# A change to a kernel

A Trainium2 kernel in raw Bass for eight cores. Each change is traced through the code before it is run; then its result is given, and at the end why.

## The inputs

From the reference program:

~~~python
kernel_name = 'mk_seq_postln_d1_jaxref_1024_aa1f2e'
def setup_inputs(seed: int = 0):
    np.random.seed(seed)
    _w = jnp.asarray
    def _L0_attn_setup():
        import jax, jax.numpy as jnp
        import numpy as np
        B, T, D = (8, 2048, 1024)
        K_SIZE = 1024
        key = jax.random.key(seed)
        ks = jax.random.split(key, 4)
        s = 0.02
        return {'minibatch': jax.random.normal(ks[0], (B, T, D), dtype=jnp.float32), 'Wq': jax.random.normal(ks[1], (D, K_SIZE), dtype=jnp.float32) * s, 'bq': jnp.zeros((K_SIZE,), dtype=jnp.float32), 'Wk': jax.random.normal(ks[2], (D, K_SIZE), dtype=jnp.float32) * s, 'bk': jnp.zeros((K_SIZE,), dtype=jnp.float32), 'Wv': jax.random.normal(ks[3], (D, D), dtype=jnp.float32) * s, 'bv': jnp.zeros((D,), dtype=jnp.float32)}
    _L0_attn_in = _L0_attn_setup()
    def _L0_ffn_setup():
        import jax, jax.numpy as jnp
        import numpy as np
        D_MODEL = 1024
        M = 64
        INNER = 16
        key = jax.random.key(seed)
        ks = jax.random.split(key, 9)
        def init(k, shape, fan_in):
            bound = 1.0 / np.sqrt(fan_in)
            return jax.random.uniform(k, shape, jnp.float32, -bound, bound)
        x = jax.random.normal(ks[0], (16, 4096, D_MODEL), dtype=jnp.float32)
        Win = init(ks[1], (D_MODEL, M), D_MODEL)
        bin_ = init(ks[2], (M,), D_MODEL)
        W1 = init(ks[3], (M, INNER), 1)
        b1 = init(ks[4], (M, INNER), 1)
        W2 = init(ks[5], (M, INNER), INNER)
        b2 = init(ks[6], (M,), INNER)
        Wout = init(ks[7], (M, D_MODEL), M)
        bout = init(ks[8], (D_MODEL,), M)
        return {'x': x, 'Win': Win, 'bin_': bin_, 'W1': W1, 'b1': b1, 'W2': W2, 'b2': b2, 'Wout': Wout, 'bout': bout}
    _L0_ffn_in = _L0_ffn_setup()
    _d = {
        "L0_attn_minibatch": _L0_attn_in["minibatch"],
        "L0_attn_Wq": _L0_attn_in["Wq"],
        "L0_attn_bq": _L0_attn_in["bq"],
        "L0_attn_Wk": _L0_attn_in["Wk"],
        "L0_attn_bk": _L0_attn_in["bk"],
        "L0_attn_Wv": _L0_attn_in["Wv"],
        "L0_attn_bv": _L0_attn_in["bv"],
        "L0_ffn_Win": _L0_ffn_in["Win"],
        "L0_ffn_bin_": _L0_ffn_in["bin_"],
        "L0_ffn_W1": _L0_ffn_in["W1"],
        "L0_ffn_b1": _L0_ffn_in["b1"],
        "L0_ffn_W2": _L0_ffn_in["W2"],
        "L0_ffn_b2": _L0_ffn_in["b2"],
        "L0_ffn_Wout": _L0_ffn_in["Wout"],
        "L0_ffn_bout": _L0_ffn_in["bout"],
    }
    _x0 = _d["L0_attn_minibatch"]
    _d["L0_attn_minibatch"] = jax.random.normal(jax.random.fold_in(jax.random.key(seed), 1), (8, 2048, 1024), dtype=_x0.dtype)
    del _x0
    return _d
~~~

## The kernel

This version passes the check below.

~~~python
import numpy as np
import concourse.bass as bass
import concourse.mybir as mybir
from concourse.bass_utils import run_bass_kernel_spmd
from contextlib import ExitStack
F32 = mybir.dt.float32
BF16 = mybir.dt.bfloat16
AF = mybir.ActivationFunctionType
ALU = mybir.AluOpType
AX = mybir.AxisListType
T, D = 2048, 1024
NT, NDC = 16, 8
M, INNER = 64, 16
NXS = 8
VS = D + M
CW = [T - 128 * jc for jc in range(NT)]
COFF = [sum(CW[:jc]) for jc in range(NT)]
PTOT = sum(CW)
NCH = [2 if w > 1024 else 1 for w in CW]
CH0 = [sum(NCH[:jc]) for jc in range(NT)]
LATE = 12
BANK6, BANK7 = 6 * 512, 7 * 512
def chunk(jc, c):
    return COFF[jc] + 1024 * c, min(1024, CW[jc] - 1024 * c)
def big_slots():
    slot, n = {}, 0
    for s in range(LATE):
        for c in range(NCH[s]):
            slot["s", s, c] = n % 3
            n += 1
        slot["k", 4 + s] = n % 3
        n += 1
        if s >= 1:
            slot["r", s - 1] = n % 3
            n += 1
        if s >= 3:
            slot["o", s - 3] = n % 3
            n += 1
    for s in range(LATE, NT + 1):
        if s < NT:
            slot["s", s, 0] = 2
        slot["r", s - 1] = s % 2
        slot["o", s - 3] = 2
    slot["o", 14], slot["o", 15] = 1, 2
    return slot
SLOT = big_slots()
BASE = [0, 1024, 2048]
def build_nc(debug=False):
    nc = bass.Bass("TRN2", target_bir_lowering=False)
    def din(name, shape):
        return nc.dram_tensor(name, shape, F32, kind="ExternalInput").ap()
    x_h = din("x", [T, D])
    xt_h = din("xt", [D, T])
    wqT_h = din("wqT", [D, D])
    wkT_h = din("wkT", [D, D])
    wv_h = din("wv", [D, D])
    wvT_h = din("wvT", [D, D])
    bq_h = din("bqT", [128, 8])
    bk_h = din("bkT", [128, 8])
    bv_h = din("bvT", [128, 8])
    bvb_h = din("bvb", [128, D])
    win_h = din("win", [D, M])
    bin_h = din("bin2", [128, 1])
    w1c_h = din("w1c", [128, 8])
    b1c_h = din("b1c", [128, 8])
    w2d_h = din("w2d", [128, 8 * M])
    b2c_h = din("b2c", [M, 1])
    wout_h = din("wout", [M, D])
    boutr_h = din("boutr", [1, D])
    mask_h = din("mask", [128, 128])
    ident_h = din("ident", [128, 128])
    z_h = nc.dram_tensor("z", [T, D], F32, kind="ExternalOutput").ap()
    left, right, sems = ExitStack(), ExitStack(), ExitStack()
    def sbl(name, shape, dtype):
        return left.enter_context(nc.sbuf_tensor(name + "_sb", shape, dtype, side="left"))
    def sem(name):
        return sems.enter_context(nc.semaphore(name))
    ps = left.enter_context(nc.psum_tensor("ps", [128, 4096], F32))
    xT = sbl("xT", [128, NDC * T], BF16)
    Kp = sbl("Kp", [128, NDC * T], BF16)
    V = sbl("V", [128, NT * VS], BF16)
    P = sbl("P", [128, PTOT], BF16)
    B = sbl("B", [128, NDC * D], BF16)
    bvb = sbl("bvb", [128, D], BF16)
    mask = sbl("mask", [128, 128], BF16)
    ident = sbl("ident", [128, 128], BF16)
    onesm = sbl("onesm", [128, 128], BF16)
    winc = sbl("winc", [128, NDC * M], BF16)
    winc2 = sbl("winc2", [128, NDC * M], BF16)
    WU = sbl("WU", [128, NDC * 65], BF16)
    w2d = sbl("w2d", [128, 8 * M], BF16)
    wout = sbl("wout", [M + 1, D], BF16)
    w1c = sbl("w1c", [128, 8], F32)
    b1c = sbl("b1c", [128, 8], F32)
    b1x = sbl("b1x", [128, 8], F32)
    bin2 = sbl("bin2", [128, 1], F32)
    b2c = sbl("b2c", [M, 1], F32)
    bq = sbl("bq", [128, 8], BF16)
    bk = sbl("bk", [128, 8], BF16)
    bv = sbl("bv", [128, 8], BF16)
    bvw = sbl("bvw", [128, M], F32)
    w_s = sbl("w_s", [128, 8], F32)
    qk_s = sbl("qk_s", [128, 1], F32)
    c_s = sbl("c_s", [128, 16], F32)
    eps = sbl("eps", [128, 1], F32)
    nm0 = sbl("nm0", [128, 16], F32)
    nm1 = sbl("nm1", [128, 16], F32)
    nmr = sbl("nmr", [128, 16], F32)
    eb = sbl("eb", [128, 32], F32)
    S_s = sbl("S_s", [128, 32], F32)
    f0 = sbl("f0", [128, 16], F32)
    St = sbl("St", [128, 16], F32)
    R1 = sbl("R1", [128, 16], F32)
    R0 = sbl("R0", [128, 16], F32)
    ysum = sbl("ysum", [128, 32], F32)
    nmean = sbl("nmean", [128, 32], F32)
    ssq = sbl("ssq", [128, 32], F32)
    lnv = sbl("lnv", [128, 32], F32)
    rstd = sbl("rstd", [128, 32], F32)
    sb2 = sbl("sb2", [128, 2 * 128], BF16)
    gTs = sbl("gTs", [M + 1, 2 * 128], BF16)
    r1 = ExitStack()
    wv = r1.enter_context(nc.sbuf_tensor("wv_sb", [128, NDC * D], BF16, side="right"))
    wkT = r1.enter_context(nc.sbuf_tensor("wkT_sb", [128, NDC * D], BF16, side="right"))
    wqT = r1.enter_context(nc.sbuf_tensor("wqT_sb", [128, NDC * D], BF16, side="right"))
    wvf = Kp[:, :].bitcast(F32)
    x0f = P[:, 0:8192].bitcast(F32)
    wvT = P[:, 8192:16384]
    bvrep = P[:, 16384:17408]
    bkrep = Kp[:, 0:D]
    winf = B[:, 0:2 * NDC * M].bitcast(F32)
    sWv = [sem(f"sWv{k}") for k in range(8)]
    sX0 = [sem(f"sX0_{k}") for k in range(8)]
    sX1 = [sem(f"sX1_{k}") for k in range(4)]
    sX2, sX3, sWk, sWq, sBv, sWvT = sem("sX2"), sem("sX3"), sem("sWk"), sem("sWq"), sem("sBv"), sem("sWvT")
    sCst, sFfn, sFb, sWin, sZst = sem("sCst"), sem("sFfn"), sem("sFb"), sem("sWin"), sem("sZst")
    sXs = [sem(f"sXs{k}") for k in range(NXS)]
    pV, pCs, pB, pW, pU, pK, pVw = (sem("pV"), sem("pCs"), sem("pB"), sem("pW"), sem("pU"),
                                    sem("pK"), sem("pVw"))
    pS, pSp, pR, pT, pG, pO = sem("pS"), sem("pSp"), sem("pR"), sem("pT"), sem("pG"), sem("pO")
    vX0, vV, vRep, vWc, vWu, vU, vVw, vSet, vOne = (
        sem("vX0"), sem("vV"), sem("vRep"), sem("vWc"), sem("vWu"), sem("vU"), sem("vVw"),
        sem("vSet"), sem("vOne"))
    vB1 = sem("vB1")
    vMax, vMin, vEb, vSum, vRc, vR0, vSc = (sem("vMax"), sem("vMin"), sem("vEb"), sem("vSum"),
                                            sem("vRc"), sem("vR0"), sem("vSc"))
    vY, vNm, vS, vG, vZp, vNm2, vZ = (sem("vY"), sem("vNm"), sem("vS"), sem("vG"), sem("vZp"),
                                      sem("vNm2"), sem("vZ"))
    aWv, aB, aK, aEx, aF0, aSq, aLn, aRs, aH, aSq2, aLn2, aRs2 = (
        sem("aWv"), sem("aB"), sem("aK"), sem("aEx"), sem("aF0"), sem("aSq"), sem("aLn"),
        sem("aRs"), sem("aH"), sem("aSq2"), sem("aLn2"), sem("aRs2"))
    emptied = {}
    def pair(k):
        return ps[:, k * 1024:(k + 1) * 1024]
    csum = ps[:, BANK6:BANK6 + 64]
    bvwp = ps[:, BANK6 + 64:BANK6 + 128]
    wp, up, qkp = BANK6 + 128, BANK6 + 136, BANK6 + 144
    VWP = (2 * 1024, 2 * 1024 + 512, BANK6 + 256)
    VWT = ((0, 7), (7, 7), (14, 2))
    with nc.Block() as block:
        xT3 = xT[:, :].rearrange("p (c t) -> p c t", c=NDC)
        xt3 = xt_h.rearrange("(c p) t -> p c t", p=128)
        V3 = V[:, :].rearrange("p (t v) -> p t v", t=NT)
        WU3 = WU[:, :].rearrange("p (c m) -> p c m", c=NDC)
        @block.gpsimd
        def _(g):
            g.wait_ge(sX0[5], 16)
            g.dma_start(out=bvb[:, :], in_=bvb_h).then_inc(sBv, 16)
            for k in range(4):
                g.dma_start(out=xT3[:, 2 * k:2 * k + 2, 512:1024],
                            in_=xt3[:, 2 * k:2 * k + 2, 512:1024]).then_inc(sX1[k], 16)
            g.dma_start(out=xT3[:, :, 1024:1536], in_=xt3[:, :, 1024:1536]).then_inc(sX2, 16)
            g.dma_start(out=xT3[:, :, 1536:2048], in_=xt3[:, :, 1536:2048]).then_inc(sX3, 16)
            g.dma_start(out=bq[:, :], in_=bq_h).then_inc(sCst, 16)
            g.dma_start(out=bk[:, :], in_=bk_h).then_inc(sCst, 16)
            g.dma_start(out=bv[:, :], in_=bv_h).then_inc(sCst, 16)
            g.dma_start(out=wkT[:, :].rearrange("p (c o) -> p c o", c=NDC),
                        in_=wkT_h.rearrange("(c p) o -> p c o", p=128)).then_inc(sWk, 16)
            g.dma_start(out=wqT[:, :].rearrange("p (c o) -> p c o", c=NDC),
                        in_=wqT_h.rearrange("(c p) o -> p c o", p=128)).then_inc(sWq, 16)
            g.dma_start(out=wvT.rearrange("p (c o) -> p c o", c=NDC),
                        in_=wvT_h.rearrange("(c p) o -> p c o", p=128)).then_inc(sWvT, 16)
            g.dma_start(out=mask[:, :], in_=mask_h).then_inc(sFfn, 16)
            g.dma_start(out=ident[:, :], in_=ident_h).then_inc(sFfn, 16)
            g.dma_start(out=w2d[:, :], in_=w2d_h).then_inc(sFfn, 16)
            g.dma_start(out=wout[0:M, :], in_=wout_h).then_inc(sFfn, 16)
            g.dma_start(out=wout[M:M + 1, :], in_=boutr_h).then_inc(sFfn, 16)
        @block.tensor
        def _(t):
            def vmm(tt, vt, kc, k):
                return t.matmul(ps[:, k * 1024 + vt * 512:k * 1024 + vt * 512 + 512],
                                xT[:, kc * T + tt * 128:kc * T + tt * 128 + 128],
                                wv[:, kc * D + vt * 512:kc * D + vt * 512 + 512],
                                start=(kc == 0), stop=(kc == 7))
            for kc in range(6):
                t.wait_ge(vX0, kc + 1)
                t.wait_ge(aWv, kc + 1)
                for tt in range(4):
                    for vt in range(2):
                        vmm(tt, vt, kc, tt)
            t.wait_ge(vX0, 8)
            t.wait_ge(aWv, 8)
            for tt in range(4):
                for vt in range(2):
                    for kc in (6, 7):
                        ins = vmm(tt, vt, kc, tt)
                ins.then_inc(pV, 1)
            for h in range(2):
                for kc in range(NDC):
                    if h == 0 and kc % 2 == 0:
                        t.wait_ge(sX1[kc // 2], 16)
                    for tt in (4 + 2 * h, 5 + 2 * h):
                        if kc == 0:
                            t.wait_ge(vV, tt - 4 + 1)
                        for vt in range(2):
                            ins = vmm(tt, vt, kc, tt - 4)
                        if kc == 7:
                            ins.then_inc(pV, 1)
            for tt in range(8, 16):
                if tt == 8:
                    t.wait_ge(sX2, 16)
                if tt == 12:
                    t.wait_ge(sX3, 16)
                k = (tt - 8) % 3
                t.wait_ge(vV, 4 + k + 1 if tt < 11 else tt - 3 + 1)
                for vt in range(2):
                    for kc in range(NDC):
                        ins = vmm(tt, vt, kc, k)
                ins.then_inc(pV, 1)
                if tt == 9:
                    t.wait_ge(vV, 8)
                    t.wait_ge(vOne, 2)
                    t.wait_ge(sWin, 16)
                    for kc in range(NDC):
                        ins = t.matmul(csum, onesm[:, :], winc2[:, kc * M:(kc + 1) * M],
                                       start=(kc == 0), stop=(kc == 7))
                    ins.then_inc(pCs, 1)
            t.wait_ge(sWk, 16)
            t.wait_ge(sWq, 16)
            t.wait_ge(sCst, 48)
            t.wait_ge(vWc, 1)
            for dc in range(NDC):
                k = (8 + dc) % 3
                if dc < 3:
                    t.wait_ge(vV, 14 + dc)
                else:
                    t.wait_ge(aB, dc - 2)
                for h in range(2):
                    for kc in range(NDC):
                        o = k * 1024 + h * 512
                        ins = t.matmul(ps[:, o:o + 512],
                                       wkT[:, kc * D + dc * 128:kc * D + dc * 128 + 128],
                                       wqT[:, kc * D + h * 512:kc * D + h * 512 + 512],
                                       start=(kc == 0), stop=(kc == 7))
                ins.then_inc(pB, 1)
                for kc in range(NDC):
                    t.matmul(ps[:, wp + dc:wp + dc + 1],
                             wqT[:, kc * D + dc * 128:kc * D + dc * 128 + 128],
                             bk[:, kc:kc + 1], start=(kc == 0), stop=(kc == 7))
                for kc in range(NDC):
                    t.matmul(ps[:, up + dc:up + dc + 1],
                             wkT[:, kc * D + dc * 128:kc * D + dc * 128 + 128],
                             bq[:, kc:kc + 1], start=(kc == 0), stop=(kc == 7))
            t.wait_ge(vRep, 2)
            for kc in range(NDC):
                t.matmul(ps[:, qkp:qkp + 1], bkrep[:, kc * 128:(kc + 1) * 128],
                         bq[:, kc:kc + 1], start=(kc == 0), stop=(kc == 7))
            t.wait_ge(vWc, 2)
            for kc in range(NDC):
                ins = t.matmul(bvwp, bvrep[:, kc * 128:(kc + 1) * 128],
                               winc[:, kc * M:(kc + 1) * M], start=(kc == 0), stop=(kc == 7))
            ins.then_inc(pW, 1)
            t.wait_ge(sWvT, 16)
            for dc in range(NDC):
                for kc in range(NDC):
                    ins = t.matmul(ps[:, BANK7 + dc * M:BANK7 + (dc + 1) * M],
                                   wvT[:, kc * D + dc * 128:kc * D + dc * 128 + 128],
                                   winc[:, kc * M:(kc + 1) * M], start=(kc == 0), stop=(kc == 7))
            ins.then_inc(pU, 1)
            for u in range(4):
                k = (1, 2, 0, 1)[u]
                if u == 0:
                    t.wait_ge(aB, 8)
                if u == 3:
                    t.wait_ge(aK, 2)
                for h in range(2):
                    oc = 2 * u + h
                    for kc in range(NDC):
                        ins = t.matmul(ps[:, k * 1024 + h * 512:k * 1024 + h * 512 + 512],
                                       B[:, kc * D + oc * 128:kc * D + oc * 128 + 128],
                                       xT[:, kc * T:kc * T + 512],
                                       start=(kc == 0), stop=(kc == 7))
                ins.then_inc(pK, 1)
            t.wait_ge(vU, 2)
            t.wait_ge(aK, 4)
            t.wait_ge(vWu, 4)
            for n in range(3):
                t0, nt = VWT[n]
                for tt in range(t0, t0 + nt):
                    o = VWP[n] + (tt - t0) * 65
                    for kc in range(NDC):
                        ins = t.matmul(ps[:, o:o + 65],
                                       xT[:, kc * T + tt * 128:kc * T + tt * 128 + 128],
                                       WU[:, kc * 65:kc * 65 + 65],
                                       start=(kc == 0), stop=(kc == 7))
                ins.then_inc(pVw, 1)
        emptied[0] = (aK, 6)
        emptied[1] = (aK, 8)
        emptied[2] = (vVw, 4)
        @block.vector
        def _(v):
            v.memset(onesm[:, :], -1.0 / D).then_inc(vOne, 1)
            v.memset(eps[:, :], 1e-5).then_inc(vSet, 1)
            v.memset(gTs[M:M + 1, :], 1.0).then_inc(vSet, 1)
            for kc in range(NDC):
                v.wait_ge(sX0[kc], 16)
                v.tensor_copy(xT3[:, kc, 0:512], x0f[:, kc * 512:(kc + 1) * 512]).then_inc(vX0, 1)
            v.wait_ge(sBv, 16)
            def vevac(tt, k):
                v.wait_ge(pV, tt + 1)
                v.tensor_tensor(V3[:, tt, 0:D], pair(k), bvb[:, :], ALU.add).then_inc(vV, 1)
            for tt in range(4):
                vevac(tt, tt)
            v.wait_ge(sWin, 16)
            v.tensor_copy(winc2[:, :], winf).then_inc(vOne, 1)
            for tt in range(4, 8):
                vevac(tt, tt - 4)
            for tt in range(8, 16):
                vevac(tt, (tt - 8) % 3)
                if tt == 10:
                    v.wait_ge(pCs, 1)
                    v.tensor_tensor(winc[:, :].rearrange("p (c m) -> p c m", c=NDC),
                                    winf.rearrange("p (c m) -> p c m", c=NDC),
                                    csum.unsqueeze(1).to_broadcast([128, NDC, M]),
                                    ALU.add).then_inc(vWc, 1)
                    v.wait_ge(vWc, 1)
                    v.tensor_scalar(winc2[:, :], winc[:, :], 2.0, None, ALU.mult).then_inc(vWc, 1)
            v.wait_ge(sFb, 64)
            v.scalar_tensor_tensor(b1x[:, :], w1c[:, :], bin2[:, 0:1], b1c[:, :],
                                   ALU.mult, ALU.add).then_inc(vB1, 1)
            v.wait_ge(sCst, 48)
            v.tensor_copy(bkrep.rearrange("p (c m) -> p c m", c=NDC),
                          bk[:, :].unsqueeze(2).to_broadcast([128, NDC, 128])).then_inc(vRep, 1)
            v.tensor_copy(bvrep.rearrange("p (c m) -> p c m", c=NDC),
                          bv[:, :].unsqueeze(2).to_broadcast([128, NDC, 128])).then_inc(vRep, 1)
            v.wait_ge(pW, 1)
            v.tensor_copy(w_s[:, :], ps[:, wp:wp + 8]).then_inc(vWu, 1)
            v.tensor_copy(WU3[:, :, 64:65], ps[:, up:up + 8].unsqueeze(2)).then_inc(vWu, 1)
            v.tensor_copy(qk_s[:, :], ps[:, qkp:qkp + 1]).then_inc(vWu, 1)
            v.tensor_copy(bvw[:, :], bvwp).then_inc(vWu, 1)
            v.wait_ge(pU, 1)
            v.tensor_copy(WU3[:, :, 0:M],
                          ps[:, BANK7:BANK7 + 512].rearrange("p (c m) -> p c m", c=NDC)
                          ).then_inc(vU, 2)
            v.wait_ge(vWu, 4)
            for n in range(3):
                t0, nt = VWT[n]
                src = ps[:, VWP[n]:VWP[n] + nt * 65].rearrange("p (t m) -> p t m", t=nt)
                v.wait_ge(pVw, n + 1)
                v.tensor_scalar(c_s[:, t0:t0 + nt].unsqueeze(2), src[:, :, 64:65], qk_s[:, 0:1],
                                None, ALU.add).then_inc(vVw, 1)
                v.tensor_tensor(V3[:, t0:t0 + nt, D:VS], src[:, :, 0:M],
                                bvw[:, :].unsqueeze(1).to_broadcast([128, nt, M]),
                                ALU.add).then_inc(vVw, 1)
        def k_evac(a, n, k):
            nt, u = n // 4, n % 4
            a.wait_ge(pK, n + 1)
            for h in range(2):
                oc = 2 * u + h
                a.activation(Kp[:, oc * T + nt * 512:oc * T + nt * 512 + 512],
                             ps[:, k * 1024 + h * 512:k * 1024 + h * 512 + 512],
                             AF.Identity, bias=w_s[:, oc:oc + 1], scale=1.0).then_inc(aK, 1)
        @block.scalar
        def _(a):
            for kc in range(NDC):
                a.wait_ge(sWv[kc], 16)
                a.activation(wv[:, kc * D:(kc + 1) * D], wvf[:, kc * D:(kc + 1) * D],
                             AF.Identity).then_inc(aWv, 1)
            for dc in range(NDC):
                a.wait_ge(pB, dc + 1)
                a.activation(B[:, dc * D:(dc + 1) * D], pair((8 + dc) % 3),
                             AF.Identity).then_inc(aB, 1)
            a.wait_ge(vWu, 1)
            for u in range(4):
                k_evac(a, u, (1, 2, 0, 1)[u])
        @block.sync
        def _(s):
            for kc in range(NDC):
                s.dma_start(out=wvf[:, kc * D:(kc + 1) * D],
                            in_=wv_h[kc * 128:(kc + 1) * 128, :]).then_inc(sWv[kc], 16)
                s.dma_start(out=x0f[:, kc * 512:(kc + 1) * 512],
                            in_=xt_h[kc * 128:(kc + 1) * 128, 0:512]).then_inc(sX0[kc], 16)
            s.dma_start(out=winf.rearrange("p (c m) -> p c m", c=NDC),
                        in_=win_h.rearrange("(c p) m -> p c m", p=128)).then_inc(sWin, 16)
            s.dma_start(out=w1c[:, :], in_=w1c_h).then_inc(sFb, 16)
            s.dma_start(out=b1c[:, :], in_=b1c_h).then_inc(sFb, 16)
            s.dma_start(out=bin2[:, :], in_=bin_h).then_inc(sFb, 16)
            s.dma_start(out=b2c[:, :], in_=b2c_h).then_inc(sFb, 16)
        r1.close()
        def sbr(name, shape, dtype):
            return right.enter_context(nc.sbuf_tensor(name + "_sb", shape, dtype, side="right"))
        xs = sbr("xs", [128, NXS * D], F32)
        HT = sbr("HT", [128, 2 * D], BF16)
        junk = sbr("junk", [128, D], BF16)
        def xsl(it):
            return xs[:, (it % NXS) * D:(it % NXS + 1) * D]
        sp_ps = ps[:, BANK6:BANK6 + M]
        st_ps = ps[:, BANK7:BANK7 + 128]
        def sb_tok(it):
            return sb2[:, (it % 2) * 128:(it % 2 + 1) * 128]
        g_ps = ps[0:M, BANK7 + 128:BANK7 + 256]
        @block.tensor
        def _(t):
            def into(k, done):
                t.wait_ge(*emptied[k])
                emptied[k] = done
            def score(jc, c):
                off, w = chunk(jc, c)
                i0 = jc * 128 + 1024 * c
                k = SLOT["s", jc, c]
                into(k, (aEx, CH0[jc] + c + 1))
                if c == 0 and jc % 4 == 0:
                    t.wait_ge(aK, 2 * jc + 8)
                for s0 in range(0, w, 512):
                    sw = min(512, w - s0)
                    diag = c == 0 and s0 == 0
                    for kc in range(NDC):
                        ins = t.matmul(ps[:, BASE[k] + s0:BASE[k] + s0 + sw],
                                       Kp[:, kc * T + jc * 128:kc * T + jc * 128 + 128],
                                       xT[:, kc * T + i0 + s0:kc * T + i0 + s0 + sw],
                                       start=(kc == 0), stop=(kc == 7 and not diag))
                    if diag:
                        ins = t.matmul(ps[:, BASE[k]:BASE[k] + 128], ident[:, :], mask[:, :],
                                       start=False, stop=True)
                ins.then_inc(pS, 1)
            def kprime(n):
                nt, u = n // 4, n % 4
                k = SLOT["k", n]
                into(k, (aK, 2 * n + 2))
                for h in range(2):
                    oc = 2 * u + h
                    for kc in range(NDC):
                        ins = t.matmul(ps[:, k * 1024 + h * 512:k * 1024 + h * 512 + 512],
                                       B[:, kc * D + oc * 128:kc * D + oc * 128 + 128],
                                       xT[:, kc * T + nt * 512:kc * T + nt * 512 + 512],
                                       start=(kc == 0), stop=(kc == 7))
                ins.then_inc(pK, 1)
            def read_s(it):
                if it == 0:
                    t.wait_ge(vVw, 6)
                else:
                    t.wait_ge(vS, it)
                for kc in range(NDC):
                    t.matmul(sp_ps, xT[:, kc * T + it * 128:kc * T + it * 128 + 128],
                             winc2[:, kc * M:(kc + 1) * M], start=(kc == 0), stop=False)
                for jc in range(it + 1):
                    o = COFF[jc] + (it - jc) * 128
                    ins = t.matmul(sp_ps, P[:, o:o + 128], V[:, jc * VS + D:(jc + 1) * VS],
                                   start=False, stop=(jc == it))
                ins.then_inc(pSp, 1)
            def read_v(it, vt, lo, hi):
                k = SLOT["r", it]
                if vt == 0 and lo == 0:
                    t.wait_ge(vSc, CH0[it] + NCH[it])
                    into(k, (vY, it + 1))
                for jc in range(lo, hi):
                    o = COFF[jc] + (it - jc) * 128
                    ins = t.matmul(ps[:, k * 1024 + vt * 512:k * 1024 + vt * 512 + 512],
                                   P[:, o:o + 128],
                                   V[:, jc * VS + vt * 512:jc * VS + vt * 512 + 512],
                                   start=(jc == 0), stop=(jc == it))
                if vt == 1 and hi == it + 1:
                    ins.then_inc(pR, 1)
            def ffn_t(it):
                t.wait_ge(vS, it + 1)
                t.matmul(st_ps, sb_tok(it), ident[:, :], start=True, stop=True).then_inc(pT, 1)
            def ffn_g(it):
                t.wait_ge(aH, 8 * it + 8)
                for k in range(8):
                    ins = t.matmul(g_ps, w2d[:, k * M:(k + 1) * M],
                                   HT[:, (it % 2) * D + k * 128:(it % 2) * D + (k + 1) * 128],
                                   start=(k == 0), stop=(k == 7))
                ins.then_inc(pG, 1)
            def ffn_o(it):
                k = SLOT["o", it]
                t.wait_ge(vG, it + 1)
                into(k, (vZp, it + 1))
                for vt in range(2):
                    ins = t.matmul(ps[:, k * 1024 + vt * 512:k * 1024 + vt * 512 + 512],
                                   gTs[:, (it % 2) * 128:(it % 2 + 1) * 128],
                                   wout[:, vt * 512:(vt + 1) * 512], start=True, stop=True)
                ins.then_inc(pO, 1)
            t.wait_ge(sFfn, 16 * 5)
            t.wait_ge(vSet, 2)
            for s in range(NT):
                if s < LATE:
                    for c in range(NCH[s]):
                        score(s, c)
                    kprime(4 + s)
                if s >= 1:
                    read_v(s - 1, 0, 0, s)
                if s >= LATE:
                    score(s, 0)
                if s >= 3:
                    ffn_g(s - 3)
                if s >= 1:
                    read_v(s - 1, 1, 0, s)
                    read_s(s - 1)
                if s >= 3:
                    ffn_o(s - 3)
                if s >= 2:
                    ffn_t(s - 2)
            read_v(15, 0, 0, 16)
            ffn_g(13)
            read_v(15, 1, 0, 8)
            ffn_o(13)
            ffn_t(14)
            read_v(15, 1, 8, 16)
            read_s(15)
            ffn_g(14)
            ffn_o(14)
            ffn_t(15)
            ffn_g(15)
            ffn_o(15)
        @block.vector
        def _(v):
            def smax(jc, c):
                off, w = chunk(jc, c)
                n = CH0[jc] + c
                b = BASE[SLOT["s", jc, c]]
                v.wait_ge(pS, n + 1)
                dst = (nm0, nm1)[c]
                v.tensor_reduce(dst[:, jc:jc + 1], ps[:, b:b + w],
                                AX.X, ALU.max, negate=True).then_inc(vMax, 1)
                if c == 1:
                    v.wait_ge(vMax, n + 1)
                    v.tensor_tensor(nmr[:, jc:jc + 1], nm0[:, jc:jc + 1], nm1[:, jc:jc + 1],
                                    ALU.min).then_inc(vMin, 1)
                    v.wait_ge(vMin, jc + 1)
                    src = nmr
                else:
                    v.wait_ge(vMax, n + 1)
                    src = nm0
                if jc == 0 and c == 0:
                    v.wait_ge(vVw, 6)
                v.scalar_tensor_tensor(eb[:, 2 * jc + c:2 * jc + c + 1], src[:, jc:jc + 1],
                                       c_s[:, jc:jc + 1], c_s[:, jc:jc + 1],
                                       ALU.subtract, ALU.add).then_inc(vEb, 1)
            def scale(jc):
                if NCH[jc] == 2:
                    v.wait_ge(aF0, jc + 1)
                    v.wait_ge(aEx, CH0[jc] + 2)
                    v.scalar_tensor_tensor(St[:, jc:jc + 1], S_s[:, 2 * jc:2 * jc + 1],
                                           f0[:, jc:jc + 1], S_s[:, 2 * jc + 1:2 * jc + 2],
                                           ALU.mult, ALU.add).then_inc(vSum, 1)
                    v.wait_ge(vSum, jc + 1)
                    v.reciprocal(R1[:, jc:jc + 1], St[:, jc:jc + 1]).then_inc(vRc, 1)
                    v.wait_ge(vRc, jc + 1)
                    v.tensor_tensor(R0[:, jc:jc + 1], R1[:, jc:jc + 1], f0[:, jc:jc + 1],
                                    ALU.mult).then_inc(vR0, 1)
                    off, w = chunk(jc, 1)
                    v.tensor_scalar(P[:, off:off + w], P[:, off:off + w], R1[:, jc:jc + 1],
                                    1.0 / 32.0, ALU.mult, ALU.mult).then_inc(vSc, 1)
                    v.wait_ge(vR0, jc + 1)
                    off, w = chunk(jc, 0)
                    v.tensor_scalar(P[:, off:off + w], P[:, off:off + w], R0[:, jc:jc + 1],
                                    1.0 / 32.0, ALU.mult, ALU.mult).then_inc(vSc, 1)
                else:
                    v.wait_ge(aEx, CH0[jc] + 1)
                    v.reciprocal(R1[:, jc:jc + 1], S_s[:, 2 * jc:2 * jc + 1]).then_inc(vRc, 1)
                    v.wait_ge(vRc, jc + 1)
                    off, w = chunk(jc, 0)
                    v.tensor_scalar(P[:, off:off + w], P[:, off:off + w], R1[:, jc:jc + 1],
                                    1.0 / 32.0, ALU.mult, ALU.mult).then_inc(vSc, 1)
            def resid(it):
                v.wait_ge(sXs[it % NXS], 16 * (it // NXS + 1))
                v.wait_ge(pR, it + 1)
                v.scalar_tensor_tensor(xsl(it), xsl(it), 2.0, pair(SLOT["r", it]),
                                       ALU.mult, ALU.add,
                                       accum_out=ysum[:, it:it + 1]).then_inc(vY, 1)
                v.wait_ge(vY, it + 1)
                v.tensor_scalar(nmean[:, it:it + 1], ysum[:, it:it + 1], -1.0 / D, None,
                                ALU.mult).then_inc(vNm, 1)
            def sev(it):
                v.wait_ge(aRs, it + 1)
                v.wait_ge(pSp, it + 1)
                if it >= 2:
                    v.wait_ge(pT, it - 1)
                v.tensor_scalar(sb_tok(it).rearrange("p (h m) -> p h m", h=2),
                                sp_ps.unsqueeze(1).to_broadcast([128, 2, M]),
                                rstd[:, it:it + 1], None, ALU.mult).then_inc(vS, 1)
            def gev(it):
                v.wait_ge(pG, it + 1)
                if it >= 2:
                    v.wait_ge(pO, it - 1)
                v.tensor_scalar(gTs[0:M, (it % 2) * 128:(it % 2) * 128 + 128], g_ps,
                                b2c[:, 0:1], None, ALU.add).then_inc(vG, 1)
            def zpre(it):
                v.wait_ge(pO, it + 1)
                v.scalar_tensor_tensor(xsl(it), xsl(it), rstd[:, it:it + 1],
                                       pair(SLOT["o", it]), ALU.mult, ALU.add,
                                       accum_out=ysum[:, 16 + it:17 + it]).then_inc(vZp, 1)
                v.wait_ge(vZp, it + 1)
                v.tensor_scalar(nmean[:, 16 + it:17 + it], ysum[:, 16 + it:17 + it], -1.0 / D,
                                None, ALU.mult).then_inc(vNm2, 1)
            def norm2(it):
                v.wait_ge(aRs2, it + 1)
                v.tensor_scalar(xsl(it), xsl(it), nmean[:, 16 + it:17 + it],
                                rstd[:, 16 + it:17 + it], ALU.add, ALU.mult).then_inc(vZ, 1)
            for s in range(NT):
                if s >= 2:
                    resid(s - 2)
                if s >= 4:
                    zpre(s - 4)
                smax(s, 0)
                if s >= 2:
                    sev(s - 2)
                if NCH[s] == 2:
                    smax(s, 1)
                if s >= 4:
                    norm2(s - 4)
                scale(s)
                if s >= 3:
                    gev(s - 3)
            resid(14)
            zpre(12)
            sev(14)
            norm2(12)
            gev(13)
            zpre(13)
            resid(15)
            gev(14)
            zpre(14)
            sev(15)
            norm2(13)
            norm2(14)
            gev(15)
            zpre(15)
            norm2(15)
        @block.scalar
        def _(a):
            def sexp(jc, c):
                off, w = chunk(jc, c)
                n = CH0[jc] + c
                b = BASE[SLOT["s", jc, c]]
                a.wait_ge(vEb, n + 1)
                a.activation(P[:, off:off + w], ps[:, b:b + w], AF.Exp,
                             bias=eb[:, 2 * jc + c:2 * jc + c + 1], scale=1.0,
                             accum_out=S_s[:, 2 * jc + c:2 * jc + c + 1]).then_inc(aEx, 1)
                if c == 1:
                    a.activation(f0[:, jc:jc + 1], nm0[:, jc:jc + 1], AF.Exp,
                                 bias=nmr[:, jc:jc + 1], scale=-1.0).then_inc(aF0, 1)
            def stat1(it):
                a.wait_ge(vNm, it + 1)
                if it >= 1:
                    a.wait_ge(aSq, it)
                a.activation(junk[:, :], xsl(it), AF.Square, bias=nmean[:, it:it + 1],
                             scale=1.0, accum_out=ssq[:, it:it + 1]).then_inc(aSq, 1)
                a.wait_ge(aSq, it + 1)
                a.activation(lnv[:, it:it + 1], ssq[:, it:it + 1], AF.Ln,
                             bias=eps[:, 0:1], scale=1.0 / D).then_inc(aLn, 1)
                a.wait_ge(aLn, it + 1)
                a.activation(rstd[:, it:it + 1], lnv[:, it:it + 1], AF.Exp,
                             scale=-0.5).then_inc(aRs, 1)
            def stat2(it):
                a.wait_ge(vNm2, it + 1)
                if it >= 1:
                    a.wait_ge(aSq2, it)
                a.activation(junk[:, :], xsl(it), AF.Square, bias=nmean[:, 16 + it:17 + it],
                             scale=1.0, accum_out=ssq[:, 16 + it:17 + it]).then_inc(aSq2, 1)
                a.wait_ge(aSq2, it + 1)
                a.activation(lnv[:, 16 + it:17 + it], ssq[:, 16 + it:17 + it], AF.Ln,
                             bias=eps[:, 0:1], scale=1.0 / D).then_inc(aLn2, 1)
                a.wait_ge(aLn2, it + 1)
                a.activation(rstd[:, 16 + it:17 + it], lnv[:, 16 + it:17 + it], AF.Exp,
                             scale=-0.5).then_inc(aRs2, 1)
            def relu(it):
                a.wait_ge(pT, it + 1)
                if it >= 2:
                    a.wait_ge(pG, it - 1)
                for k in range(8):
                    a.activation(HT[:, (it % 2) * D + k * 128:(it % 2) * D + (k + 1) * 128],
                                 st_ps, AF.Relu, bias=b1x[:, k:k + 1],
                                 scale=w1c[:, k:k + 1]).then_inc(aH, 1)
            a.wait_ge(vSet, 1)
            a.wait_ge(vB1, 1)
            for s in range(NT):
                if s >= 3:
                    relu(s - 3)
                if s >= 2:
                    stat1(s - 2)
                sexp(s, 0)
                if s >= 4:
                    stat2(s - 4)
                if NCH[s] == 2:
                    sexp(s, 1)
                if s < LATE:
                    k_evac(a, 4 + s, SLOT["k", 4 + s])
            relu(13)
            stat1(14)
            stat2(12)
            relu(14)
            stat2(13)
            stat1(15)
            stat2(14)
            relu(15)
            stat2(15)
        @block.sync
        def _(s):
            s.wait_ge(pU, 1)
            for it in range(NXS):
                s.dma_start(out=xsl(it), in_=x_h[it * 128:(it + 1) * 128, :]
                            ).then_inc(sXs[it], 16)
            for it in range(NT):
                s.wait_ge(vZ, it + 1)
                s.dma_start(out=z_h[it * 128:(it + 1) * 128, :], in_=xsl(it)).then_inc(sZst, 16)
                if it + NXS < NT:
                    s.wait_ge(sZst, 16 * (it + 1))
                    s.dma_start(out=xsl(it + NXS),
                                in_=x_h[(it + NXS) * 128:(it + NXS + 1) * 128, :]
                                ).then_inc(sXs[it % NXS], 16)
            s.wait_ge(sZst, 16 * NT)
    right.close()
    left.close()
    sems.close()
    return nc
def _host_layout(inputs):
    f32 = np.float32
    def get(name):
        return np.asarray(inputs[name], dtype=f32)
    def by_half(a):
        return a.reshape(M, 8, 2).transpose(2, 0, 1).reshape(128, 8)
    w2d = np.zeros((2, M, 8, M), dtype=f32)
    rows = np.arange(M)
    w2 = by_half(get("L0_ffn_W2")).reshape(2, M, 8)
    for hh in range(2):
        w2d[hh, rows, :, rows] = w2[hh]
    at = np.arange(128)
    d = {
        "wqT": get("L0_attn_Wq").T,
        "wkT": get("L0_attn_Wk").T,
        "wv": get("L0_attn_Wv"),
        "wvT": get("L0_attn_Wv").T,
        "bqT": get("L0_attn_bq").reshape(8, 128).T,
        "bkT": get("L0_attn_bk").reshape(8, 128).T,
        "bvT": get("L0_attn_bv").reshape(8, 128).T,
        "bvb": np.broadcast_to(get("L0_attn_bv")[None, :], (128, D)),
        "win": get("L0_ffn_Win"),
        "bin2": np.tile(get("L0_ffn_bin_").reshape(M, 1), (2, 1)),
        "w1c": by_half(get("L0_ffn_W1")),
        "b1c": by_half(get("L0_ffn_b1")),
        "w2d": w2d.reshape(128, 8 * M),
        "b2c": get("L0_ffn_b2").reshape(M, 1),
        "wout": get("L0_ffn_Wout"),
        "boutr": get("L0_ffn_bout").reshape(1, D),
        "mask": np.where(at[None, :] >= at[:, None], f32(0.0), f32(-1e30)),
        "ident": np.eye(128, dtype=f32),
    }
    return {k: np.ascontiguousarray(a) for k, a in d.items()}
def kernel(**inputs):
    xfull = np.ascontiguousarray(np.asarray(inputs["L0_attn_minibatch"], dtype=np.float32))
    shared = _host_layout(inputs)
    nc = build_nc()
    in_maps = []
    for b in range(8):
        m = dict(shared)
        m["x"] = np.ascontiguousarray(xfull[b])
        m["xt"] = np.ascontiguousarray(xfull[b].T)
        in_maps.append(m)
    res = run_bass_kernel_spmd(nc, in_maps, core_ids=list(range(8)))
    return np.stack([np.asarray(r["z"], dtype=np.float32) for r in res.results], axis=0)
~~~

## The check

Each version is built for the chip and then run in the instruction-level simulator with its race detector on. The run must end, and the outputs must be finite and agree with the reference within bounds. A version can fail by a data race, a semaphore race, a deadlock, NaN or inf, wrong values, a read of memory that it has not written, or a refusal by the build. The simulator fills memory that was never written with NaN and refuses most reads of bytes that still belong to an earlier tile. The race detector takes semaphore waits and drains, with what follows from them, as order. Queue order serves between TensorE's matmuls and transposes, except in the row-tile case below; on another engine it does not order a compute instruction's write after an earlier compute instruction's read, whatever the distance. It also counts as data races, when nothing orders them, two engines on one PSUM bank and 32-partition quadrant, reads included; two matmuls from different row tiles of one tiling mode into one bank and quadrant; and two Pool instructions in which different Q7 cores both read or both write the same 16 partitions, the cores being counted from each operand's start partition. A wait on an engine's compute instruction covers its earlier compute instructions. Most reads of SBUF or PSUM bytes last written under another tensor's name are refused, padding included.

## Change 1, to the kernel above

~~~diff
--- before.py
+++ after.py
@@ -19,6 +19,7 @@
 NCH = [2 if w > 1024 else 1 for w in CW]
 CH0 = [sum(NCH[:jc]) for jc in range(NT)]
 LATE = 12
+NRA = 5
 BANK6, BANK7 = 6 * 512, 7 * 512
 def chunk(jc, c):
     return COFF[jc] + 1024 * c, min(1024, CW[jc] - 1024 * c)
@@ -36,12 +37,13 @@
         if s >= 3:
             slot["o", s - 3] = n % 3
             n += 1
+    slot["o", 9] = 2
     for s in range(LATE, NT + 1):
         if s < NT:
             slot["s", s, 0] = 2
         slot["r", s - 1] = s % 2
-        slot["o", s - 3] = 2
-    slot["o", 14], slot["o", 15] = 1, 2
+        slot["o", s - 2] = 2
+    slot["o", 15] = 1
     return slot
 SLOT = big_slots()
 BASE = [0, 1024, 2048]
@@ -95,6 +97,9 @@
     b1x = sbl("b1x", [128, 8], F32)
     bin2 = sbl("bin2", [128, 1], F32)
     b2c = sbl("b2c", [M, 1], F32)
+    b2x = sbl("b2x", [M, 1], F32)
+    nb1 = sbl("nb1", [128, 8], F32)
+    b1h = sbl("b1h", [128, 8], BF16)
     bq = sbl("bq", [128, 8], BF16)
     bk = sbl("bk", [128, 8], BF16)
     bv = sbl("bv", [128, 8], BF16)
@@ -141,7 +146,7 @@
     vX0, vV, vRep, vWc, vWu, vU, vVw, vSet, vOne = (
         sem("vX0"), sem("vV"), sem("vRep"), sem("vWc"), sem("vWu"), sem("vU"), sem("vVw"),
         sem("vSet"), sem("vOne"))
-    vB1 = sem("vB1")
+    vB1, vH, pB2 = sem("vB1"), sem("vH"), sem("pB2")
     vMax, vMin, vEb, vSum, vRc, vR0, vSc = (sem("vMax"), sem("vMin"), sem("vEb"), sem("vSum"),
                                             sem("vRc"), sem("vR0"), sem("vSc"))
     vY, vNm, vS, vG, vZp, vNm2, vZ = (sem("vY"), sem("vNm"), sem("vS"), sem("vG"), sem("vZp"),
@@ -338,6 +343,9 @@
             v.wait_ge(sFb, 64)
             v.scalar_tensor_tensor(b1x[:, :], w1c[:, :], bin2[:, 0:1], b1c[:, :],
                                    ALU.mult, ALU.add).then_inc(vB1, 1)
+            v.wait_ge(vB1, 1)
+            v.tensor_scalar(nb1[:, :], b1x[:, :], -1.0, None, ALU.mult).then_inc(vB1, 1)
+            v.tensor_copy(b1h[:, :], b1x[:, :]).then_inc(vB1, 1)
             v.wait_ge(sCst, 48)
             v.tensor_copy(bkrep.rearrange("p (c m) -> p c m", c=NDC),
                           bk[:, :].unsqueeze(2).to_broadcast([128, NDC, 128])).then_inc(vRep, 1)
@@ -461,9 +469,10 @@
             def read_v(it, vt, lo, hi):
                 k = SLOT["r", it]
                 if vt == 0 and lo == 0:
-                    t.wait_ge(vSc, CH0[it] + NCH[it])
                     into(k, (vY, it + 1))
                 for jc in range(lo, hi):
+                    if vt == 0 and jc == it:
+                        t.wait_ge(vSc, CH0[it] + NCH[it])
                     o = COFF[jc] + (it - jc) * 128
                     ins = t.matmul(ps[:, k * 1024 + vt * 512:k * 1024 + vt * 512 + 512],
                                    P[:, o:o + 128],
@@ -473,9 +482,12 @@
                     ins.then_inc(pR, 1)
             def ffn_t(it):
                 t.wait_ge(vS, it + 1)
+                if it == 0:
+                    t.wait_ge(vB1, 4)
                 t.matmul(st_ps, sb_tok(it), ident[:, :], start=True, stop=True).then_inc(pT, 1)
             def ffn_g(it):
-                t.wait_ge(aH, 8 * it + 8)
+                t.wait_ge(aH, NRA * (it + 1))
+                t.wait_ge(vH, (8 - NRA) * (it + 1))
                 for k in range(8):
                     ins = t.matmul(g_ps, w2d[:, k * M:(k + 1) * M],
                                    HT[:, (it % 2) * D + k * 128:(it % 2) * D + (k + 1) * 128],
@@ -492,33 +504,46 @@
                 ins.then_inc(pO, 1)
             t.wait_ge(sFfn, 16 * 5)
             t.wait_ge(vSet, 2)
-            for s in range(NT):
-                if s < LATE:
-                    for c in range(NCH[s]):
-                        score(s, c)
-                    kprime(4 + s)
+            t.wait_ge(vB1, 3)
+            for k in range(NRA, 8):
+                ins = t.matmul(ps[0:M, BANK7:BANK7 + 1], w2d[:, k * M:(k + 1) * M], b1h[:, k:k + 1],
+                               start=(k == NRA), stop=(k == 7))
+            ins.then_inc(pB2, 1)
+            for s in range(LATE):
+                for c in range(NCH[s]):
+                    score(s, c)
+                kprime(4 + s)
+                if s == LATE - 1:
+                    ffn_g(s - 3)
                 if s >= 1:
                     read_v(s - 1, 0, 0, s)
-                if s >= LATE:
-                    score(s, 0)
-                if s >= 3:
+                if s == LATE - 1:
+                    ffn_o(s - 3)
+                    ffn_t(s - 2)
+                elif s >= 3:
                     ffn_g(s - 3)
                 if s >= 1:
                     read_v(s - 1, 1, 0, s)
+                if s == LATE - 1:
+                    ffn_g(s - 2)
+                if s >= 1:
                     read_s(s - 1)
-                if s >= 3:
-                    ffn_o(s - 3)
-                if s >= 2:
-                    ffn_t(s - 2)
-            read_v(15, 0, 0, 16)
-            ffn_g(13)
-            read_v(15, 1, 0, 8)
-            ffn_o(13)
-            ffn_t(14)
-            read_v(15, 1, 8, 16)
-            read_s(15)
-            ffn_g(14)
-            ffn_o(14)
+                if s == LATE - 1:
+                    ffn_o(s - 2)
+                else:
+                    if s >= 3:
+                        ffn_o(s - 3)
+                    if s >= 2:
+                        ffn_t(s - 2)
+            for s in range(LATE, NT + 1):
+                read_v(s - 1, 0, 0, s)
+                if s < NT:
+                    score(s, 0)
+                ffn_t(s - 2)
+                read_v(s - 1, 1, 0, s)
+                ffn_g(s - 2)
+                read_s(s - 1)
+                ffn_o(s - 2)
             ffn_t(15)
             ffn_g(15)
             ffn_o(15)
@@ -594,7 +619,15 @@
                 if it >= 2:
                     v.wait_ge(pO, it - 1)
                 v.tensor_scalar(gTs[0:M, (it % 2) * 128:(it % 2) * 128 + 128], g_ps,
-                                b2c[:, 0:1], None, ALU.add).then_inc(vG, 1)
+                                b2x[:, 0:1], None, ALU.add).then_inc(vG, 1)
+            def vrelu(it):
+                v.wait_ge(pT, it + 1)
+                if it >= 2:
+                    v.wait_ge(pG, it - 1)
+                for k in range(NRA, 8):
+                    v.tensor_scalar(HT[:, (it % 2) * D + k * 128:(it % 2) * D + (k + 1) * 128],
+                                    st_ps, w1c[:, k:k + 1], nb1[:, k:k + 1],
+                                    ALU.mult, ALU.max).then_inc(vH, 1)
             def zpre(it):
                 v.wait_ge(pO, it + 1)
                 v.scalar_tensor_tensor(xsl(it), xsl(it), rstd[:, it:it + 1],
@@ -607,7 +640,13 @@
                 v.wait_ge(aRs2, it + 1)
                 v.tensor_scalar(xsl(it), xsl(it), nmean[:, 16 + it:17 + it],
                                 rstd[:, 16 + it:17 + it], ALU.add, ALU.mult).then_inc(vZ, 1)
-            for s in range(NT):
+            v.wait_ge(pB2, 1)
+            v.tensor_tensor(b2x[:, :], b2c[:, :], ps[0:M, BANK7:BANK7 + 1],
+                            ALU.add).then_inc(vB1, 1)
+            v.wait_ge(vB1, 4)
+            for s in range(LATE):
+                if s >= 3:
+                    vrelu(s - 3)
                 if s >= 2:
                     resid(s - 2)
                 if s >= 4:
@@ -617,25 +656,36 @@
                     sev(s - 2)
                 if NCH[s] == 2:
                     smax(s, 1)
+                if s == LATE - 1:
+                    gev(s - 3)
                 if s >= 4:
                     norm2(s - 4)
                 scale(s)
-                if s >= 3:
+                if s == LATE - 1:
+                    vrelu(s - 2)
+                    zpre(s - 3)
+                    gev(s - 2)
+                elif s >= 3:
                     gev(s - 3)
-            resid(14)
-            zpre(12)
-            sev(14)
-            norm2(12)
-            gev(13)
-            zpre(13)
+            for s in range(LATE, NT + 1):
+                resid(s - 2)
+                zpre(s - 3)
+                sev(s - 2)
+                vrelu(s - 2)
+                if s < NT:
+                    smax(s, 0)
+                norm2(s - 4)
+                if s < NT:
+                    scale(s)
+                gev(s - 2)
             resid(15)
-            gev(14)
             zpre(14)
             sev(15)
+            vrelu(15)
             norm2(13)
-            norm2(14)
             gev(15)
             zpre(15)
+            norm2(14)
             norm2(15)
         @block.scalar
         def _(a):
@@ -678,13 +728,13 @@
                 a.wait_ge(pT, it + 1)
                 if it >= 2:
                     a.wait_ge(pG, it - 1)
-                for k in range(8):
+                for k in range(NRA):
                     a.activation(HT[:, (it % 2) * D + k * 128:(it % 2) * D + (k + 1) * 128],
                                  st_ps, AF.Relu, bias=b1x[:, k:k + 1],
                                  scale=w1c[:, k:k + 1]).then_inc(aH, 1)
             a.wait_ge(vSet, 1)
-            a.wait_ge(vB1, 1)
-            for s in range(NT):
+            a.wait_ge(vB1, 4)
+            for s in range(LATE):
                 if s >= 3:
                     relu(s - 3)
                 if s >= 2:
@@ -694,16 +744,21 @@
                     stat2(s - 4)
                 if NCH[s] == 2:
                     sexp(s, 1)
-                if s < LATE:
-                    k_evac(a, 4 + s, SLOT["k", 4 + s])
-            relu(13)
+                k_evac(a, 4 + s, SLOT["k", 4 + s])
+                if s == LATE - 1:
+                    relu(s - 2)
+                    stat2(s - 3)
+            for s in range(LATE, NT):
+                stat1(s - 2)
+                relu(s - 2)
+                sexp(s, 0)
+                stat2(s - 3)
             stat1(14)
-            stat2(12)
             relu(14)
             stat2(13)
             stat1(15)
+            relu(15)
             stat2(14)
-            relu(15)
             stat2(15)
         @block.sync
         def _(s):
~~~

### Trace

1. The diff, hunk by hunk.
- `NRA = 5` splits the eight relu blocks into 0..4 on ScalarE and 5..7 on VectorE.
- `big_slots`: `slot["o", 9] = 2`, then `o(s-2) = 2` for s = 12..16, and `o15 = 1`.
- New SBUF tensors are `b2x` [64,1] F32, `nb1` [128,8] F32 and `b1h` [128,8] BF16. New semaphores are `vH` and `pB2`.
- The first VectorE block computes `nb1` and `b1h`, taking `vB1` to 3.
- `read_v` moves its `vSc` wait to `jc == it`.
- `ffn_t(0)` waits `vB1` 4, and `ffn_g` waits on `aH` and `vH`.
- TensorE adds three matmuls into bank 7 column 0, and its loop is reordered from s = 11.
- VectorE adds `vrelu`, a `b2x` computation, and a reordered loop. `gev` now adds `b2x`.
- ScalarE `relu` does five blocks, and its tail is reordered.

2. Space. The large left tensors are xT 32768, Kp 32768, V 34816, P 34816, B 16384, bvb 2048, three 256s, winc and winc2 2048, WU 1040, w2d 1024 and wout 2048, which makes 160528. The small ones add 2880, giving 163408. The first right group adds 49152, so the old total is 212560. The new tensors add 4 + 32 + 16 = 52, giving 212612 against about 208 KiB. With each tensor rounded to 32 bytes the total is 212832. It fits.

3. Algebra and operands. `vrelu` computes max(w1·s, -b1x), which is relu(w1·s + b1x) - b1x. The missing part is the sum over k = 5..7 of w2d_k.T @ b1x_k, which the three new matmuls place on 64 partitions; `b2x` adds it to `b2c`. The two pointer scalars `w1c` and `nb1` share one dtype, F32; that two in one instruction share a dtype is what the Trainium skill's VectorE scalar page requires. The `b1h` matmul is BF16 by BF16. Values and operands are sound.

4. Start-up order. `nb1` and `b1h` follow `v.wait_ge(vB1, 1)`; TensorE waits `vB1` 3 before reading `b1h`. Could bank 7 still be under read there? TensorE passed `t.wait_ge(vU, 2)`, so the copy into `WU3` is done. `b2x` waits `pB2`, and its increment makes `vB1` 4, which ScalarE and `ffn_t(0)` wait for. The `w2d` load is covered by `t.wait_ge(sFfn, 16 * 5)`. All `vB1` increments come from one engine. This closes.

5. The moved `vSc` wait. In `read_v(it)` the matmuls jc < it run before it. Block jc was waited for when `read_v(jc)` ran its last trip in half 0: for it = 10, jc = 9 was covered by `read_v(9)`. For it = 0 the only trip waits. Half 1 and `read_s` come later in TensorE order. This closes.

6. Slots near the seam. Through s = 10 the counter n reaches 3 + 4 + 4 + 25 + 12 = 48. At s = 11: s11 = 0, k15 = 1, r10 = 2, o8 = 0, and o9 = 2 is added. `read_v(10)` follows o7 in slot 2 and waits `vZp` 8, from `zpre(7)`. `ffn_o(8)` waits `aEx` for score 11. `ffn_o(9)` waits `vY` 11, from `resid(10)`, the first VectorE item of s = 12; that needs `pR` 11, already issued. `score(12)` waits `vZp` 10, from `zpre(9)`, next after `resid(10)`. No cycle appears.

7. The s = 11 waits across engines. VectorE runs `vrelu(8)`, `resid(9)`, `zpre(7)`, `smax(11)`, `sev(9)`, `gev(8)`, `norm2(7)`, `scale(11)`, `vrelu(9)`, `zpre(8)`, `gev(9)`. TensorE's `ffn_g(8)` needs `vH` 27 and `aH` 45, met by `vrelu(8)` and `relu(8)`. `ffn_t(9)` needs `vS` 10 from `sev(9)`. `vrelu(9)` needs `pT` 10 and `gev(9)` needs `pG` 10, and both producers precede `ffn_o(9)`. ScalarE's `relu(9)` and `stat2(8)` follow `k_evac(15)`. Progress holds.

8. The late loop and end. At s = 12, `ffn_t(10)` needs `sev(10)`, which needs `pSp` 11 and `aRs` 11 from `stat1(10)`. `ffn_g(10)` needs both relus. `ffn_o(10)` waits `aEx` of score 12 and `gev(10)`. At s = 16, `norm2(12)` uses `stat2(12)`, run by ScalarE at s = 15. `ffn_o(15)` takes slot 1, emptied by `resid(14)`. The counts end at `aH` 80 and `vH` 48. No deadlock is found.

9. Bank 7 between TensorE and the readers. `ffn_t(it)` overwrites `st_ps` after `ffn_g(it-1)` has waited both relu halves, and after `ffn_o(it-1)` has waited `gev(it-1)` through `vG`. `ffn_g(it)` writes `g_ps` in the same bank only after `aH` and `vH`. TensorE against each reader closes.

10. Do the two readers of `st_ps` meet each other? ScalarE runs `a.wait_ge(pT, it + 1)`, then five activations reading `st_ps`. VectorE runs `v.wait_ge(pT, it + 1)`, then three `tensor_scalar` reading `st_ps`. `st_ps` is `ps[:, BANK7:BANK7 + 128]`, so both read bank 7 in all four quadrants. The Trainium skill's PSUM page says two engines on one bank and quadrant collide even when both only read, ScalarE against VectorE included.

11. Does anything order them? For it = 0, at s = 3, ScalarE reaches `relu(0)` after `k_evac(6)`. VectorE reaches `vrelu(0)` after `scale(2)` and, for s = 2, no `gev`. Both wait only `pT` 1; the `pG` wait starts at it = 2. `aH` and `vH` are waited for solely by TensorE's `ffn_g`, which comes after both. ScalarE's next VectorE wait, `vNm` 2 in `stat1(1)`, lies after `relu(0)`, and VectorE's next ScalarE wait lies after `vrelu(0)`.

12. A middle and the last trip. For it = 10, VectorE runs `sev(10)`, then `vrelu(10)`; ScalarE runs `stat1(10)`, then `relu(10)`. `sev(10)` waits `aRs` 11, which precedes `relu(10)` and does not cover it. For it = 15 both again hang on `pT` 16 alone. The pair stays unordered on every trip.

13. Forecast. Space, operands, values, slots and progress close. The concurrent reads of bank 7 in `relu` and `vrelu` are unordered from it = 0 on every schedule, and the detector counts reads by two engines on one bank and quadrant. The run should be refused for a data race in PSUM, first at s = 3.

Verdict before the run: it fails with a data race (chance of passing: 4 in 100).

### Result

The version failed with a data race.

~~~text
PsumBankConflict: PSUM bank conflict (core 0): DVE READ(ps) and the earlier Activation READ(ps) both use PSUM bank 7, partitions 0-31, and nothing orders them: the earlier instruction is Activation instruction #43 and engine DVE is only synchronized with Activation instructions through #40.
Prior Instruction I-3113 : ACT Activation out=[dt.bfloat16@HT_sb_set:[[2048, 128], [1, 128]]] in=[dt.float32@ps_set+3584:[[4096, 128], [1, 128]], dt.float32@b1x_sb_set:[[8, 128], [1, 1]], dt.float32@w1c_sb_set:[[8, 128], [1, 1]], 0] func=ActivationFunctionType.Relu  update:S[aH]++1
Current Instruction I-2561 : DVE TensorScalarPtr out=[dt.bfloat16@HT_sb_set+640:[[2048, 128], [1, 128]]] in=[dt.float32@ps_set+3584:[[4096, 128], [1, 128]], dt.float32@w1c_sb_set+5:[[8, 128], [1, 1]], dt.float32@nb1_sb_set+5:[[8, 128], [1, 1]]] op0=AluOpType.mult reverse0=False op1=AluOpType.max reverse1=False apply_transpose=False is_tensor_scalar_addr=False is_scalar_tensor_tensor=False is_tensor_tensor_scan=False negate_second_output=False  update:S[vH]++1
~~~

## Trying a fix

Steps 10 and 11 found this fault. Counting activations, #43 is `relu(0)` with k = 0 and #40 is the third `f0`, the last one `scale(2)` waits for. Output offset 640 is `vrelu(0)` with k = 5. `vrelu` must wait for its trip's five `aH` increments before reading `st_ps`.

~~~diff
--- before.py
+++ after.py
@@ -622,4 +622,5 @@
                                 b2x[:, 0:1], None, ALU.add).then_inc(vG, 1)
             def vrelu(it):
+                v.wait_ge(aH, NRA * (it + 1))
                 v.wait_ge(pT, it + 1)
                 if it >= 2:
~~~

Every `vrelu(it)` now follows `relu(it)`; `relu(it + 1)` follows through `vH`, `ffn_g(it)` and `pT`, so bank 7 has one reader at a time. The new risk is a cycle: at s below 12, at `vrelu(9)`, in the late loop and for trip 15, all that ScalarE needs up to its relu stands earlier in VectorE's program. No space is added. A hidden fault in the reordered tail or in the values remains possible. Chance of passing: 88 in 100.

The patched version passed the check.

The run confirms that the added `aH` wait removes the reported conflict and leaves a program that ends with right values; the patched version was not run on a chip. The patch cures the fault: the five ScalarE reads of `st_ps` now end before the three VectorE reads begin. It gives up the overlap of the two relu halves but keeps the split. A wait on `vH` in `relu` is the mirror place, untested.

## Why change 1 failed

The rule is in the Trainium skill's PSUM page and in the check: two engines on one bank and quadrant collide, reads included. Before the change only ScalarE read `st_ps`, and `gev`, VectorE's reader of bank 7 in that loop, was ordered against it through TensorE's counts.

A chip would be harmed if the reads overlap: the page measured ScalarE-read with VectorE-read on one bank and quadrant as an error with wrong data.

The trace in hindsight. Steps 10 and 11 decided it. Step 12 is false in "For it = 15 both again hang on `pT` 16 alone": both relus also wait `pG` 14 there. That is a TensorE count too, so the pair stays unordered. Step 13's "first at s = 3" is borne out by the count of activations in the try. Progress and values, closed in steps 3 to 8, agree with the patched version's pass.

To carry over. When ScalarE and VectorE both access one PSUM bank and quadrant, at the same or at different columns, check whether the accesses are ordered, reads against reads included; a shared wait on the TensorE producer does not order the two readers.
